# Field self-attention layers and a dense tower over gathered embeddings

A Trainium2 kernel in raw Bass, and a series of changes to it. Each change is traced through the code, then its result is given.

The batch is cut into 16 tiles of 128 rows, and each tile's attention into 24 units: three layers of eight units, each covering eight row pairs. Pool gathers embedding rows into the ring `emb` and, once they are transposed into `embT`, reshuffles them into `xs` (the Vector engine does this for the first tile). The Tensor engine forms scores and values in the PSUM tensor `SV`, transposes the softmax weights through `X0` and `X1`, accumulates attention in `Ob` and runs the dense tower in `Mb`. The Scalar engine does the exponentials and most PSUM copies, the Vector engine the maxima, sums and normalisation, and the sync engine moves half of `v_sb` to the other partitions in `v_x`. Each engine runs its own step loop, and counted semaphores such as `sv_ps`, `v_ready`, `t_ps`, `pt_ready` and `o_ps` order them.

## The reference

~~~python
import numpy as np
import jax
import jax.numpy as jnp
def _softmax(x, axis=-1):
    return jax.nn.softmax(x, axis=axis)
def _gelu(x):
    return jax.nn.gelu(x, approximate=True)
def _silu(x):
    return jax.nn.silu(x)
def _sigmoid(x):
    return jax.nn.sigmoid(x)
def _layernorm(x, axis=-1, eps=1e-05):
    m = jnp.mean(x, axis=axis, keepdims=True)
    v = jnp.var(x, axis=axis, keepdims=True)
    return (x - m) / jnp.sqrt(v + eps)
def _scatter_add(tgt, idx, src, axis=0):
    return tgt.at[idx].add(src)
def _segment_sum(src, seg, n):
    return jax.ops.segment_sum(src, seg, n)
kernel_name = 'mk_rec_standalone_d1_rec_r8_1d18ba'
def setup_inputs(seed: int=0):
    np.random.seed(seed)
    _w = jnp.asarray
    def _rec_inputs():
        import jax
        import jax.numpy as jnp
        _rk = jax.random.key(seed)
        r_X = jax.random.randint(jax.random.fold_in(_rk, 1), (2048, 39), 0, 1000, jnp.int32)
        return r_X
    r_X = _rec_inputs()
    def _L0_rec_setup():
        import jax, jax.numpy as jnp
        import numpy as np
        NUM_FIELDS = 39
        VOCAB_PER_FIELD = 1000
        EMB = 64
        HEADS = 2
        LAYERS = 3
        BATCH = 2048
        FLAT = NUM_FIELDS * EMB
        def _mhsa(x, Wq, Wk, Wv, Wr):
            B, n, D = x.shape
            dh = D // HEADS
            q = (x @ Wq).reshape(B, n, HEADS, dh)
            k = (x @ Wk).reshape(B, n, HEADS, dh)
            v = (x @ Wv).reshape(B, n, HEADS, dh)
            scores = jnp.einsum('bihd,bjhd->bhij', q, k)
            attn = jax.nn.softmax(scores, axis=-1)
            out = jnp.einsum('bhij,bjhd->bihd', attn, v).reshape(B, n, D)
            out = out + x @ Wr
            return jax.nn.relu(out)
        key = jax.random.key(seed)
        ks = jax.random.split(key, 12)
        X = jax.random.randint(ks[0], (BATCH, NUM_FIELDS), 0, VOCAB_PER_FIELD, dtype=jnp.int64 if jax.config.jax_enable_x64 else jnp.int32)
        emb_table = jax.random.normal(ks[1], (NUM_FIELDS * VOCAB_PER_FIELD, EMB), jnp.float32) * 0.05
        WQ = jax.random.normal(ks[2], (LAYERS, EMB, EMB), jnp.float32) * 0.05
        WK = jax.random.normal(ks[3], (LAYERS, EMB, EMB), jnp.float32) * 0.05
        WV = jax.random.normal(ks[4], (LAYERS, EMB, EMB), jnp.float32) * 0.05
        WR = jax.random.normal(ks[5], (LAYERS, EMB, EMB), jnp.float32) * 0.05
        W1 = jax.random.normal(ks[6], (FLAT, 512), jnp.float32) * 0.02
        b1 = jnp.zeros((512,), jnp.float32)
        W2 = jax.random.normal(ks[7], (512, 256), jnp.float32) * 0.02
        b2 = jnp.zeros((256,), jnp.float32)
        W3 = jax.random.normal(ks[8], (256, 1), jnp.float32) * 0.02
        b3 = jnp.zeros((1,), jnp.float32)
        Wlin = jax.random.normal(ks[9], (FLAT, 1), jnp.float32) * 0.02
        return {'X': X, 'emb_table': emb_table, 'WQ': WQ, 'WK': WK, 'WV': WV, 'WR': WR, 'W1': W1, 'b1': b1, 'W2': W2, 'b2': b2, 'W3': W3, 'b3': b3, 'Wlin': Wlin}
    _L0_rec_all = _L0_rec_setup()
    _L0_rec_in = {k: v for k, v in _L0_rec_all.items() if k in ('emb_table', 'WQ', 'WK', 'WV', 'WR', 'W1', 'b1', 'W2', 'b2', 'W3', 'b3', 'Wlin')}
    del _L0_rec_all
    return {'r_X': r_X, 'L0_rec_emb_table': _L0_rec_in['emb_table'], 'L0_rec_WQ': _L0_rec_in['WQ'], 'L0_rec_WK': _L0_rec_in['WK'], 'L0_rec_WV': _L0_rec_in['WV'], 'L0_rec_WR': _L0_rec_in['WR'], 'L0_rec_W1': _L0_rec_in['W1'], 'L0_rec_b1': _L0_rec_in['b1'], 'L0_rec_W2': _L0_rec_in['W2'], 'L0_rec_b2': _L0_rec_in['b2'], 'L0_rec_W3': _L0_rec_in['W3'], 'L0_rec_b3': _L0_rec_in['b3'], 'L0_rec_Wlin': _L0_rec_in['Wlin']}
def reference(r_X, L0_rec_emb_table, L0_rec_WQ, L0_rec_WK, L0_rec_WV, L0_rec_WR, L0_rec_W1, L0_rec_b1, L0_rec_W2, L0_rec_b2, L0_rec_W3, L0_rec_b3, L0_rec_Wlin):
    import jax
    import jax.numpy as jnp
    def _L0_rec_ref(X, emb_table, WQ, WK, WV, WR, W1, b1, W2, b2, W3, b3, Wlin):
        import jax, jax.numpy as jnp
        import numpy as np
        NUM_FIELDS = 39
        VOCAB_PER_FIELD = 1000
        EMB = 64
        HEADS = 2
        LAYERS = 3
        BATCH = 2048
        FLAT = NUM_FIELDS * EMB
        def _mhsa(x, Wq, Wk, Wv, Wr):
            B, n, D = x.shape
            dh = D // HEADS
            q = (x @ Wq).reshape(B, n, HEADS, dh)
            k = (x @ Wk).reshape(B, n, HEADS, dh)
            v = (x @ Wv).reshape(B, n, HEADS, dh)
            scores = jnp.einsum('bihd,bjhd->bhij', q, k)
            attn = jax.nn.softmax(scores, axis=-1)
            out = jnp.einsum('bhij,bjhd->bihd', attn, v).reshape(B, n, D)
            out = out + x @ Wr
            return jax.nn.relu(out)
        offsets = jnp.arange(NUM_FIELDS, dtype=X.dtype) * VOCAB_PER_FIELD
        embed_x = emb_table[X + offsets[None, :]]
        att = embed_x
        for i in range(LAYERS):
            att = _mhsa(att, WQ[i], WK[i], WV[i], WR[i])
        B = att.shape[0]
        att_output = jax.nn.relu(att.reshape(B, FLAT) @ Wlin)
        h = embed_x.reshape(B, FLAT)
        h = jax.nn.relu(h @ W1 + b1)
        h = jax.nn.relu(h @ W2 + b2)
        dnn_output = jax.nn.relu(h @ W3 + b3)
        return jax.nn.sigmoid(att_output + dnn_output)
    y = _L0_rec_ref(r_X, L0_rec_emb_table, L0_rec_WQ, L0_rec_WK, L0_rec_WV, L0_rec_WR, L0_rec_W1, L0_rec_b1, L0_rec_W2, L0_rec_b2, L0_rec_W3, L0_rec_b3, L0_rec_Wlin)
    return y
_drawn_inputs = setup_inputs
def setup_inputs(seed=0):
    import zlib
    import numpy as np
    out = dict(_drawn_inputs(seed))
    spreads = {'L0_rec_b1': (0.0, 0.8), 'L0_rec_b2': (0.0, 0.8)}
    factors = {'L0_rec_emb_table': 8.0,
     'L0_rec_WQ': 8.0,
     'L0_rec_WK': 8.0,
     'L0_rec_WV': 8.0,
     'L0_rec_WR': 8.0,
     'L0_rec_W1': 8.0,
     'L0_rec_W2': 8.0,
     'L0_rec_W3': 8.0,
     'L0_rec_Wlin': 8.0}
    for name, (base, spread) in spreads.items():
        noise = np.random.default_rng([zlib.crc32(name.encode()), seed]).standard_normal(out[name].shape)
        drawn = base * np.exp(spread * noise) if base else spread * noise
        out[name] = jnp.asarray(drawn.astype(out[name].dtype))
    for name, factor in factors.items():
        out[name] = (out[name] * factor).astype(out[name].dtype)
    return out
~~~

## The kernel

This version passes the check below.

~~~python
import itertools
from contextlib import ExitStack
import concourse.bass as bass
from concourse import mybir
F32 = mybir.dt.float32
F32R = mybir.dt.float32r
I32 = mybir.dt.int32
ALU = mybir.AluOpType
ACTF = mybir.ActivationFunctionType
AX = mybir.AxisListType
def autoint(nc, X, table, WQ, WK, WV, WR, W1, b1, W2, b2, W3, b3, Wlin, out):
    BATCH, F = X.shape
    VOCAB = table.shape[0] // F
    D = table.shape[1]
    L = WQ.shape[0]
    H = 2
    DH = D // H
    N1, N2 = W1.shape[1], W2.shape[1]
    TB = 128
    TILES = BATCH // TB
    NP = TB // 2
    UP = 8
    C = UP * F
    UL = NP // UP
    NU = L * UL
    TOTAL = TILES * NU
    XC = NP * F
    FC = (F + 1) // 2
    LASTW = (F - 2 * (FC - 1)) * D
    BK = 4
    NB = FC // BK
    ER = 10
    HF = H * F
    FOLDS = (F - 1).bit_length()
    KR = 64 + F
    W = 512
    KC = N1 // 128
    EAT = W - TB
    G = UP
    SR = 256
    YR = HF + D
    VS = 3
    PS = 2
    XS = 5
    EXP_AT, PV_AT, NEW_AT = 1, 2, 3
    LEAD = 2
    STEPS = TOTAL + NEW_AT + 1
    H1T_AT = FC - 1
    L2_PARTS = [range(0, KC // 2)] + [range(c, c + 1) for c in range(KC // 2, KC)]
    L2_AT = H1T_AT + 1
    CONVERT_AHEAD = 2
    CR = 3
    WS = 4
    L2_LAST = L2_AT + len(L2_PARTS) - 1
    SUM_AT = 0
    W3_AT = 2
    NEXT = 17
    FIELDS_AT = [2, 2, 2, 2, 2, 2, 2, 2, 1, 2, 0, 2, 0, 2, 2, 0, 2, 2, 2, 0, 2, 2, 2, 2]
    FIRST_FIELDS_AT = [10] + 9 * [2] + [1, 2, 1, 2, 2, 1, 2]
    SHUFFLE_AT = {8: 0, 10: 1, 12: 2, 15: 3, 19: 4}
    LAG = NU - NEXT
    GATHERED = list(itertools.accumulate(FIELDS_AT[NEXT:] + FIELDS_AT[:NEXT]))
    FIRST_GATHERED = list(itertools.accumulate(FIRST_FIELDS_AT))
    def chunk_steps(gathered, first, start):
        steps = []
        for n in range(FC):
            ready = first + next(i for i, done in enumerate(gathered) if done >= min(2 * n + 2, F)) + 1
            steps.append(max(ready, steps[-1] + 1 if steps else start))
        return steps
    CHUNK_STEPS = chunk_steps(GATHERED, -LAG, -3)
    FIRST_CHUNK_STEPS = chunk_steps(FIRST_GATHERED, 0, 0)
    def chunk_at(s):
        if s in FIRST_CHUNK_STEPS:
            return 1, FIRST_CHUNK_STEPS.index(s)
        for t in (s // NU + 1, s // NU + 2):
            at = s - (t - 1) * NU
            if 1 < t < TILES and at in CHUNK_STEPS:
                return t, CHUNK_STEPS.index(at)
        return None
    def fields_at(s):
        if s < len(FIRST_GATHERED):
            return 1, range(FIRST_GATHERED[s] - FIRST_FIELDS_AT[s], FIRST_GATHERED[s])
        t, i = (s + LAG) // NU + 1, (s + LAG) % NU
        n = FIELDS_AT[s % NU]
        return (t, range(GATHERED[i] - n, GATHERED[i])) if 1 < t < TILES else (t, range(0))
    ctx = ExitStack()
    with ctx:
        def sb(name, shape, dt=F32):
            return ctx.enter_context(nc.sbuf_tensor(name, shape, dt))
        def bank(name):
            return ctx.enter_context(nc.psum_tensor(name, [128, W], F32))
        def sem(name):
            return ctx.enter_context(nc.semaphore(name))
        ident = sb("ident", [128, 128])
        ones_c = sb("ones_c", [128, 1])
        w_hi = sb("w_hi", [128, L, 3 * 128], F32R)
        w_lo = sb("w_lo", [128, L, 3 * 128], F32R)
        w1_hi = sb("w1_hi", [128, FC, N1], F32R)
        w1_lo = sb("w1_lo", [128, FC, N1], F32R)
        w2 = sb("w2", [128, KC, N2])
        b1_b = sb("b1_b", [128, N1])
        b2_b = sb("b2_b", [128, N2])
        w3_b = sb("w3_b", [128, N2])
        b3_b = sb("b3_b", [128, 1])
        wl_in = sb("wl_in", [F, 2, D])
        wl = sb("wl", [128, F])
        idx_in = sb("idx_in", [128, TILES, F], I32)
        f_off = sb("f_off", [128, F], I32)
        idx_t = sb("idx_t", [128, 2, F], I32)
        emb = sb("emb", [128, ER, 2 * D])
        embT = sb("embT", [128, 2, FC, TB])
        c_hi = sb("c_hi", [128, CR, TB], F32R)
        c_lo = sb("c_lo", [128, CR, TB], F32R)
        xs = sb("xs", [128, 2, XC])
        w1_in = xs[:, 1, 0:WS * N1].rearrange("q (s n) -> q s n", n=N1)
        x_hi = sb("x_hi", [128, XS, C], F32R)
        x_lo = sb("x_lo", [128, XS, C], F32R)
        w_all = embT[:, 1].rearrange("q c b -> q (c b)")[:, 0:L * (3 * 128 + D)].rearrange("q (l c) -> q l c", l=L)
        yv = sb("yv", [128, L, UP, YR])
        v_sb = sb("v_sb", [KR, VS, H, G, DH])
        v_x = sb("v_x", [KR, VS, G, DH])
        mx = sb("mx", [KR, G, H])
        sd = sb("sd", [KR, G, H, F])
        pe_sb = sd
        den = sb("den", [KR, G, H])
        rd = sb("rd", [KR, G, H])
        pn = sb("pn", [KR, PS, G, H, F])
        pt = sb("pt", [KR, 2, G, F])
        red = sb("red", [128, TILES * NP])
        w_in = red[0:D, 0:2 * L * D].rearrange("q (k d) -> q k d", d=D)
        wT = red[0:D, 2 * L * D:4 * L * D].rearrange("q (k d) -> q k d", d=D)
        h1 = sb("h1", [128, N1])
        h1T = sb("h1T", [128, KC, 128])
        h2 = sb("h2", [128, N2])
        h2w = sb("h2w", [128, N2])
        dnn = sb("dnn", [128, TILES])
        att_o = sb("att_o", [128, TILES])
        dnn_o = sb("dnn_o", [128, TILES])
        tot = sb("tot", [128, TILES])
        y_out = sb("y_out", [TILES, 128])
        X0, X1, Ob, Mb = (bank(n) for n in ("X0", "X1", "Ob", "Mb"))
        XB = [X0, X1]
        SV = ctx.enter_context(nc.psum_tensor("SV", [128, 4 * W], F32))
        sv_regions = SV[0:KR, :].rearrange("q (g w) -> q g w", w=SR)
        sv_scores = sv_regions[:, :, 0:HF].rearrange("q g (h f) -> q g h f", f=F)
        sv_values = sv_regions[:, :, HF:HF + D].rearrange("q g (h c) -> q h g c", c=DH)
        ld_w = sem("ld_w")
        ld_i = sem("ld_i")
        ld_d = sem("ld_d")
        pre_pool = sem("pre_pool")
        pre_dve = sem("pre_dve")
        pre_pe = sem("pre_pe")
        weights_ready = sem("weights_ready")
        ld_w1 = [sem(f"ld_w1_{k}") for k in range(WS)]
        w1_hi_ready = sem("w1_hi_ready")
        w1_lo_ready = sem("w1_lo_ready")
        c_hi_ready = sem("c_hi_ready")
        c_lo_ready = sem("c_lo_ready")
        idx_ready = sem("idx_ready")
        idx_copied = sem("idx_copied")
        gathered = [sem(f"gathered{k}") for k in range(2 * ER)]
        first_tr_ps = sem("first_tr_ps")
        first_embT = sem("first_embT")
        tr_ps = sem("tr_ps")
        embT_ready = sem("embT_ready")
        shuffled = sem("shuffled")
        l1_ps = sem("l1_ps")
        h1_ready = sem("h1_ready")
        h1T_ps = sem("h1T_ps")
        h1T_ready = sem("h1T_ready")
        l2_ps = sem("l2_ps")
        h2_ready = sem("h2_ready")
        h2w_ready = sem("h2w_ready")
        lin_mult = sem("lin_mult")
        lin_sum = sem("lin_sum")
        dchain = sem("dchain")
        xh_ready = sem("xh_ready")
        xl_ready = sem("xl_ready")
        y_ps = sem("y_ps")
        y_ready = sem("y_ready")
        sv_ps = sem("sv_ps")
        v_ready = sem("v_ready")
        v_moved = [sem(f"v_moved{k}") for k in range(VS)]
        mx_ready = sem("mx_ready")
        sd_ready = sem("sd_ready")
        e_ready = sem("e_ready")
        den_ready = sem("den_ready")
        rd_ready = sem("rd_ready")
        pn_ready = sem("pn_ready")
        t_ps = sem("t_ps")
        pt_ready = sem("pt_ready")
        o_ps = sem("o_ps")
        x_new = sem("x_new")
        fin_pe = sem("fin_pe")
        fin_dve = sem("fin_dve")
        fin_act = sem("fin_act")
        stored = sem("stored")
        LD_W = 16 * (2 + 2 * L + 2 * L + 2)
        LD_D = 16 * 5
        block = ctx.enter_context(nc.Block())
        def regions(j):
            return slice(j * (G // 2), (j + 1) * (G // 2))
        def landed(eng, t, f):
            at = f % (2 * ER)
            eng.wait_ge(gathered[at], 16 * (t * len(range(at, F, 2 * ER)) + f // (2 * ER) + 1))
        def chunk_count(t, n):
            return (t - 1) * FC + n + 1
        def layer_of(u):
            return (u % NU) // UL
        def tile_step(s):
            return s // NU, s % NU
        def outputs(u):
            return u // NU * (NU - UL) + min(u % NU + 1, NU - UL)
        def last_outputs(u):
            return u // NU * UL + max(u % NU + 1 - (NU - UL), 0)
        def x_buffer(l):
            return min(l, 1)
        def weighted_outputs(u):
            return xs[:, 1, layer_cols(u)].rearrange("q (p f) -> q p f", f=F)
        def converted_at(s):
            t, n = tile_step(s + CONVERT_AHEAD + 1)
            return (t, n) if n < FC and t < TILES else None
        def chunk_embedded(eng, t, n):
            if t > 0:
                eng.wait_ge(embT_ready, chunk_count(t, n))
            else:
                eng.wait_ge(first_embT, n // BK + 1)
        def layer_cols(u):
            return slice((u % UL) * C, (u % UL + 1) * C)
        def x_pair(u, e, p):
            at = (u % UL) * C + p * F
            return xs[64 * e:64 * e + D, x_buffer(layer_of(u)), at:at + F]
        def at_least(eng, semaphore, value):
            if value > 0:
                eng.wait_ge(semaphore, value)
        @block.sync
        def _(sp):
            sp.dma_start(idx_in[:], X.rearrange("(t p) f -> p t f", p=TB)).then_inc(ld_i, 16)
            sp.dma_start(w_in[:, 0:L, :], WQ.rearrange("l d c -> d l c")).then_inc(ld_w, 16)
            sp.dma_start(w_in[:, L:2 * L, :], WK.rearrange("l d c -> d l c")).then_inc(ld_w, 16)
            sp.wait_ge(pre_pool, 1)
            for l in range(L):
                for e in range(2):
                    lo = 64 * e
                    sp.dma_start(w_all[lo:lo + D, l, 256 + lo:256 + lo + D], WR[l]).then_inc(ld_w, 16)
                    sp.dma_start(w_all[lo:lo + D, l, 384:384 + D], WV[l]).then_inc(ld_w, 16)
            for e in range(2):
                sp.dma_start(wl_in[:, e, :], Wlin.rearrange("(f d) o -> f (d o)", f=F)).then_inc(ld_w, 16)
            sp.dma_start(w2[:], W2.rearrange("(c p) n -> p c n", p=128)).then_inc(ld_d, 16)
            sp.dma_start(b1_b[:], b1[None, :].to_broadcast([128, N1])).then_inc(ld_d, 16)
            sp.dma_start(b2_b[:], b2[None, :].to_broadcast([128, N2])).then_inc(ld_d, 16)
            sp.dma_start(w3_b[:], W3.rearrange("n o -> o n").to_broadcast([128, N2])).then_inc(ld_d, 16)
            sp.dma_start(b3_b[:], b3[None, :].to_broadcast([128, 1])).then_inc(ld_d, 16)
            for n in range(FC):
                w = LASTW if n == FC - 1 else 128
                at_least(sp, w1_lo_ready, n - WS + 1)
                sp.dma_start(w1_in[0:w, n % WS, :], W1[n * 128:n * 128 + w, :]).then_inc(ld_w1[n % WS], 16)
            for u in range(TOTAL):
                sp.wait_ge(v_ready, u + 1)
                for b in range(2):
                    lo, hi = 64 * b, 64 * (1 - b)
                    sp.dma_start(v_x[hi:hi + F, u % VS, :, :], v_sb[lo:lo + F, u % VS, 1 - b, :, :]).then_inc(v_moved[u % VS], 16)
            sp.wait_ge(fin_act, 1)
            sp.dma_start(out.rearrange("(t p) o -> t (p o)", p=128), y_out[:]).then_inc(stored, 16)
            sp.wait_ge(stored, 16)
        def shuffle(eng, t, k, e, odd):
            n = BK - 1 if odd and k == NB - 1 else BK
            src = embT[64 * odd:64 * odd + D, t % 2, k * BK:k * BK + n, NP * e:NP * (e + 1)]
            dst = xs[64 * e:64 * e + D, 0, :].rearrange("q (p f) -> q f p", f=F)
            f0 = 2 * BK * k + odd
            return eng.tensor_copy(dst[:, f0:f0 + 2 * (n - 1) + 1:2, :], src)
        @block.gpsimd
        def _(pool):
            nc.gpsimd.memset(w_all, 0.0).then_inc(pre_pool, 1)
            nc.gpsimd.iota(f_off[:], pattern=[[VOCAB, F]], base=0, channel_multiplier=0).then_inc(pre_pool, 1)
            nc.gpsimd.memset(ident[:], 0.0).then_inc(pre_pool, 1)
            pool.wait_ge(pre_pool, 3)
            nc.gpsimd.affine_select(out=ident[:], in_=ident[:], compare_op=ALU.not_equal, fill=1.0, base=0,
                                    pattern=[[-1, 128]], channel_multiplier=1).then_inc(pre_pool, 1)
            def gather(t, f):
                n = f // 2
                if f == 0:
                    nc.gpsimd.tensor_copy(idx_t[:, t % 2, :], idx_in[:, t, :]).then_inc(idx_copied, 1)
                    pool.wait_ge(idx_copied, t + 1)
                before = t * FC + n - ER
                if f % 2 == 0 and 0 <= before < FC:
                    pool.wait_ge(first_tr_ps, before // BK + 1)
                elif f % 2 == 0 and before >= FC:
                    pool.wait_ge(tr_ps, before - FC + 1)
                nc.gpsimd.indirect_dma_start(
                    out=emb[:, n % ER, f % 2 * D:(f % 2 + 1) * D], out_offset=None, in_=table,
                    in_offset=bass.IndirectOffsetOnAxis(ap=idx_t[:, t % 2, f:f + 1], axis=0),
                ).then_inc(gathered[f % (2 * ER)], 16)
            def shuffle_for(t, k):
                pool.wait_ge(embT_ready, (t - 1) * FC + BK * (k + 1))
                pool.wait_ge(sv_ps, 2 * ((t - 1) * NU + UL))
                pool.wait_ge(xl_ready, (t - 1) * NU + UL)
                for e in range(2):
                    for odd in range(2):
                        pool.wait_ge(shuffled, t * NB * 4 + k * 4 + e * 2 + odd)
                        shuffle(nc.gpsimd, t, k, e, odd).then_inc(shuffled, 1)
                pool.wait_ge(shuffled, t * NB * 4 + k * 4 + 4)
            pool.wait_ge(idx_ready, 1)
            for f in range(F):
                gather(0, f)
            pool.wait_ge(first_tr_ps, NB)
            for s in range(TOTAL):
                t, ts = tile_step(s)
                at_least(pool, o_ps, s - PV_AT)
                for f in fields_at(s)[1]:
                    gather(fields_at(s)[0], f)
                shuffles = ts in SHUFFLE_AT and t + 1 < TILES
                if shuffles:
                    for back in range(min(4, s + 1)):
                        for f in fields_at(s - back)[1]:
                            landed(pool, fields_at(s - back)[0], f)
                    shuffle_for(t + 1, SHUFFLE_AT[ts])
        @block.tensor
        def _(pe):
            pe.wait_ge(pre_pool, 4)
            pe.wait_ge(ld_w, LD_W)
            for k in range(2 * L):
                nc.tensor.transpose(X0[0:D, k * D:(k + 1) * D], w_in[:, k, :], ident[0:D, 0:D])
            nc.tensor.transpose(X1[0:128, 0:F], wl_in[:].rearrange("f e d -> f (e d)"),
                                ident[0:F, 0:F]).then_inc(pre_pe, 1)
            pe.wait_ge(pre_dve, 1)
            for l in range(L):
                for h in range(H):
                    for e in range(2):
                        last = nc.tensor.matmul([Ob, Mb][h][64 * e:64 * e + D, l * D:(l + 1) * D],
                                                wT[DH * h:DH * (h + 1), L + l, :],
                                                wT[DH * h:DH * (h + 1), l, :], start=True, stop=True)
            last.then_inc(pre_pe, 1)
            pe.wait_ge(weights_ready, 1)
            pe.wait_ge(ld_d, LD_D)
            def first_embedding(k):
                at_least(pe, first_embT, k)
                for c in range(BK):
                    n = k * BK + c
                    w = LASTW if n == FC - 1 else 128
                    for f in range(2 * n, min(2 * n + 2, F)):
                        landed(pe, 0, f)
                    last = nc.tensor.transpose(Mb[0:w, c * 128:(c + 1) * 128], emb[:, n % ER, 0:w], ident[:])
                last.then_inc(first_tr_ps, 1)
            def embedding(t, n, alone):
                w = LASTW if n == FC - 1 else 128
                for f in range(2 * n, min(2 * n + 2, F)):
                    landed(pe, t, f)
                at_least(pe, embT_ready, chunk_count(t, n) - 1)
                nc.tensor.matmul(Ob[0:w, EAT:EAT + TB], emb[:, n % ER, 0:w], ident[:], start=alone, stop=True,
                                 is_transpose=True, skip_group_check=True).then_inc(tr_ps, 1)
            def first_layer(t, n):
                i = t * FC + n
                pe.wait_ge(c_lo_ready, i + 1)
                if n == 0:
                    at_least(pe, h2_ready, t)
                nc.tensor.matmul(Mb[:], c_lo[:, i % CR, :], w1_hi[:, n, :], start=(n == 0), stop=False)
                nc.tensor.matmul(Mb[:], c_hi[:, i % CR, :], w1_lo[:, n, :], start=False, stop=False)
                return nc.tensor.matmul(Mb[:], c_hi[:, i % CR, :], w1_hi[:, n, :], start=False, stop=(n == FC - 1))
            def dense(t, s):
                if s < FC - 1:
                    last = first_layer(t, s + 1)
                    if s == FC - 2:
                        last.then_inc(l1_ps, 1)
                elif s == H1T_AT:
                    pe.wait_ge(h1_ready, t + 1)
                    for c in range(KC):
                        last = nc.tensor.transpose(Mb[:, c * 128:(c + 1) * 128], h1[:, c * 128:(c + 1) * 128], ident[:])
                    last.then_inc(h1T_ps, 1)
                elif s <= L2_LAST:
                    pe.wait_ge(h1T_ready, t + 1)
                    for c in L2_PARTS[s - L2_AT]:
                        last = nc.tensor.matmul(Mb[:, 0:N2], h1T[:, c, :], w2[:, c, :], start=(c == 0), stop=(c == KC - 1))
                    if s == L2_LAST:
                        last.then_inc(l2_ps, 1)
                elif t + 1 < TILES:
                    first_layer(t + 1, 0)
            def product(out_ps, l, at, slot):
                nc.tensor.matmul(out_ps, w_hi[:, l, at:at + 128], x_lo[:, slot, :], start=True, stop=False)
                nc.tensor.matmul(out_ps, w_lo[:, l, at:at + 128], x_hi[:, slot, :], start=False, stop=False)
                return nc.tensor.matmul(out_ps, w_hi[:, l, at:at + 128], x_hi[:, slot, :], start=False, stop=True)
            def transposes(u):
                for g in range(G):
                    for b, h in ((0, 0), (1, 1), (0, 1), (1, 0)):
                        lo, po = 64 * b, 64 * h
                        last = nc.tensor.matmul(XB[b][po:po + F, g * F:(g + 1) * F], pn[lo:lo + F, u % PS, g, h, :],
                                                ident[lo:lo + F, lo:lo + F], start=True, stop=True, skip_group_check=True)
                last.then_inc(t_ps, 1)
            def scores(u):
                l = layer_of(u)
                for j in range(2):
                    if j == 0:
                        at_least(pe, v_ready, u)
                    for pp in range(2):
                        for e, b in ((0, 0), (1, 1), (0, 1), (1, 0)):
                            p = 4 * j + 2 * pp + b
                            at = ((2 * j + e) * 2 + pp) * SR
                            last = nc.tensor.matmul(SV[64 * b:64 * b + F, at:at + YR], x_pair(u, e, p),
                                                    yv[64 * e:64 * e + D, l, p, :],
                                                    start=True, stop=True, skip_group_check=True)
                    last.then_inc(sv_ps, 1)
            def attended(u):
                pe.wait_ge(v_moved[u % VS], 32 * (u // VS + 1))
                pe.wait_ge(pt_ready, 2 * u + 1)
                for p in itertools.chain(range(0, UP, 2), range(1, UP, 2)):
                    j, pp, b = p // 4, p % 4 // 2, p % 2
                    if p == 1:
                        pe.wait_ge(pt_ready, 2 * u + 2)
                    for e in range(2):
                        g = (2 * j + e) * 2 + pp
                        for h in range(H):
                            lo, po = 64 * h, 64 * e + DH * h
                            v = v_sb[lo:lo + F, u % VS, h, g, :] if b == h else v_x[lo:lo + F, u % VS, g, :]
                            last = nc.tensor.matmul(Ob[po:po + DH, p * F:(p + 1) * F], v, pt[lo:lo + F, b, g, :],
                                                    start=False, stop=True, skip_group_check=True)
                last.then_inc(o_ps, 1)
            for k in range(NB):
                first_embedding(k)
            pe.wait_ge(first_embT, NB)
            pe.wait_ge(w1_lo_ready, FC)
            first_layer(0, 0)
            for s in range(STEPS):
                t, ts = tile_step(s)
                u = s - PV_AT
                if s < TOTAL:
                    pe.wait_ge(xl_ready, s + 1)
                    for h in range(H):
                        at_least(pe, pt_ready, 2 * (u - 1) + h + 1)
                        product(XB[h][:, 0:C], layer_of(s), h * 128, s % XS).then_inc(y_ps, 1)
                    dense(t, ts)
                if 0 < u <= TOTAL:
                    if layer_of(u - 1) == L - 1:
                        pe.wait_ge(lin_mult, last_outputs(u - 1))
                    else:
                        pe.wait_ge(x_new, outputs(u - 1))
                if 0 <= u < TOTAL:
                    if chunk_at(s - 1):
                        pe.wait_ge(embT_ready, chunk_count(*chunk_at(s - 1)))
                    product(Ob[:, 0:C], layer_of(u), 256, u % XS)
                if chunk_at(s):
                    embedding(*chunk_at(s), u < 0)
                if 0 <= u < TOTAL:
                    pe.wait_ge(pn_ready, u + 1)
                    pe.wait_ge(y_ready, min(2 * s + 2, 2 * TOTAL))
                    transposes(u)
                if s < TOTAL:
                    pe.wait_ge(y_ready, 2 * s + 2)
                    scores(s)
                if 0 <= u < TOTAL:
                    attended(u)
            pe.wait_ge(lin_sum, TILES * UL)
            for t in range(TILES):
                for e in range(2):
                    lo = 64 * e
                    last = nc.tensor.matmul(X0[lo:lo + NP, t:t + 1], red[lo:lo + D, t * NP:(t + 1) * NP],
                                            ones_c[lo:lo + D, :], start=True, stop=True)
            last.then_inc(fin_pe, 1)
            pe.wait_ge(fin_dve, 2)
            nc.tensor.transpose(X1[0:TILES, 0:128], tot[:], ident[:]).then_inc(fin_pe, 1)
        @block.scalar
        def _(act):
            def first_embedding(k):
                act.wait_ge(first_tr_ps, k + 1)
                n = BK - 1 if k == NB - 1 else BK
                last = nc.scalar.copy(embT[:, 0, k * BK:k * BK + n, :].rearrange("q c b -> q (c b)"), Mb[:, 0:n * 128])
                if n < BK:
                    last = nc.scalar.copy(embT[0:LASTW, 0, k * BK + n, :], Mb[0:LASTW, n * 128:])
                last.then_inc(first_embT, 1)
            def evacuate_embedding(t, n):
                w = LASTW if n == FC - 1 else 128
                act.wait_ge(tr_ps, chunk_count(t, n))
                nc.scalar.copy(embT[0:w, t % 2, n, :], Ob[0:w, EAT:EAT + TB]).then_inc(embT_ready, 1)
            def split_high(u):
                if u % NU < UL:
                    act.wait_ge(shuffled, (u // NU + 1) * NB * 4)
                else:
                    act.wait_ge(x_new, outputs(u - UL))
                at_least(act, o_ps, u - XS + 1)
                nc.scalar.copy(x_hi[:, u % XS, :], xs[:, x_buffer(layer_of(u)), layer_cols(u)]).then_inc(xh_ready, 1)
            def convert_high(t, n):
                i = t * FC + n
                w = LASTW if n == FC - 1 else 128
                chunk_embedded(act, t, n)
                if i >= CR:
                    at_least(act, o_ps, (i - CR) // FC * NU + (i - CR) % FC - PV_AT)
                    act.wait_ge(c_lo_ready, i - CR + 1)
                nc.scalar.copy(c_hi[0:w, i % CR, :], embT[0:w, t % 2, n, :]).then_inc(c_hi_ready, 1)
            act.wait_ge(weights_ready, 1)
            for k in range(NB):
                for n in range(k * BK, (k + 1) * BK):
                    w = LASTW if n == FC - 1 else 128
                    act.wait_ge(ld_w1[n % WS], 16 * (n // WS + 1))
                    nc.scalar.copy(w1_hi[0:w, n, :], w1_in[0:w, n % WS, :]).then_inc(w1_hi_ready, 1)
                first_embedding(k)
                if k == 0:
                    for n in range(CONVERT_AHEAD + 1):
                        convert_high(0, n)
            for u in range(LEAD):
                split_high(u)
            for s in range(STEPS):
                t, ts = tile_step(s)
                u = s - NEW_AT
                if 0 <= u < TOTAL and layer_of(u) < L - 1:
                    act.wait_ge(o_ps, u + 1)
                    if layer_of(u) == 0:
                        at_least(act, lin_sum, (u // NU - 1) * UL + u % UL + 1)
                    nc.scalar.activation(xs[:, 1, layer_cols(u)], Ob[:, 0:C], ACTF.Relu).then_inc(x_new, 1)
                if chunk_at(s - 1):
                    at_least(act, o_ps, s - PV_AT)
                    evacuate_embedding(*chunk_at(s - 1))
                if s + LEAD < TOTAL:
                    split_high(s + LEAD)
                if s < TOTAL:
                    at_least(act, sv_ps, 2 * s)
                    for h in range(H):
                        act.wait_ge(y_ps, 2 * s + h + 1)
                        nc.scalar.copy(yv[:, layer_of(s), :, h * F:(h + 1) * F],
                                       XB[h][:, 0:C].rearrange("q (p f) -> q p f", f=F)).then_inc(y_ready, 1)
                u = s - EXP_AT
                if 0 <= u < TOTAL:
                    at_least(act, pn_ready, u)
                    act.wait_ge(sd_ready, 2 * u + 2)
                    nc.scalar.activation(pe_sb[:], sd[:], ACTF.Exp).then_inc(e_ready, 1)
                    at_least(act, o_ps, u - VS + 1)
                    nc.scalar.copy(v_sb[:, u % VS, :, :, :], sv_values).then_inc(v_ready, 1)
                if s < TOTAL and ts == H1T_AT:
                    act.wait_ge(h1T_ps, t + 1)
                    nc.scalar.activation(h1T[:].rearrange("q k b -> q (k b)"), Mb[:], ACTF.Relu).then_inc(h1T_ready, 1)
                u = s - PV_AT
                if 0 <= u < TOTAL:
                    at_least(act, o_ps, u)
                    act.wait_ge(t_ps, u + 1)
                    for b in range(2):
                        nc.scalar.copy(pt[:, b, :, :].rearrange("q g f -> q (g f)"),
                                       XB[b][0:KR, 0:C]).then_inc(pt_ready, 1)
                if converted_at(s):
                    convert_high(*converted_at(s))
            act.wait_ge(fin_pe, 2)
            nc.scalar.activation(y_out[:], X1[0:TILES, 0:128], ACTF.Sigmoid).then_inc(fin_act, 1)
        @block.vector
        def _(dve):
            nc.vector.memset(SV[:], 0.0)
            nc.vector.memset(ones_c[:], 1.0)
            nc.vector.memset(w1_hi[LASTW:, FC - 1, :].bitcast(F32), 0.0)
            nc.vector.memset(w1_lo[LASTW:, FC - 1, :].bitcast(F32), 0.0)
            dve.wait_ge(ld_i, 16)
            dve.wait_ge(pre_pool, 2)
            nc.vector.tensor_tensor(idx_in[:], idx_in[:],
                                    f_off[:, None, :].to_broadcast([128, TILES, F]), ALU.add).then_inc(idx_ready, 1)
            dve.wait_ge(pre_pe, 1)
            nc.vector.tensor_copy(wl[:], X1[:, 0:F])
            nc.vector.tensor_copy(red[0:D, 2 * L * D:4 * L * D], X0[0:D, 0:2 * L * D]).then_inc(pre_dve, 1)
            for l in range(L):
                nc.vector.tensor_copy(yv[:, l, :, HF:YR], w_all[:, l:l + 1, 384:384 + D].to_broadcast([128, UP, D]))
            dve.wait_ge(pre_pe, 2)
            for e in range(2):
                lo = 64 * e
                for h in range(H):
                    last = nc.vector.tensor_copy(
                        w_all[lo:lo + D, :, h * 128 + lo:h * 128 + lo + D],
                        [Ob, Mb][h][lo:lo + D, 0:L * D].rearrange("q (l d) -> q l d", l=L))
            last.then_inc(dchain, 1)
            dve.wait_ge(dchain, 1)
            nc.vector.tensor_copy(w_hi[:], w_all[:, :, 0:384]).then_inc(dchain, 1)
            dve.wait_ge(dchain, 2)
            nc.vector.tensor_tensor(w_lo[:], w_all[:, :, 0:384], w_hi[:], ALU.subtract).then_inc(weights_ready, 1)
            dve.wait_ge(ld_d, LD_D)
            def split_low(u):
                dve.wait_ge(xh_ready, u + 1)
                nc.vector.tensor_tensor(x_lo[:, u % XS, :], xs[:, x_buffer(layer_of(u)), layer_cols(u)], x_hi[:, u % XS, :],
                                        ALU.subtract).then_inc(xl_ready, 1)
            def convert_low(t, n):
                i = t * FC + n
                w = LASTW if n == FC - 1 else 128
                dve.wait_ge(c_hi_ready, i + 1)
                nc.vector.tensor_tensor(c_lo[0:w, i % CR, :], embT[0:w, t % 2, n, :], c_hi[0:w, i % CR, :],
                                        ALU.subtract).then_inc(c_lo_ready, 1)
            for k in range(NB):
                for n in range(k * BK, (k + 1) * BK):
                    w = LASTW if n == FC - 1 else 128
                    dve.wait_ge(w1_hi_ready, n + 1)
                    nc.vector.tensor_tensor(w1_lo[0:w, n, :], w1_in[0:w, n % WS, :], w1_hi[0:w, n, :],
                                            ALU.subtract).then_inc(w1_lo_ready, 1)
                dve.wait_ge(first_embT, k + 1)
                if k == 0:
                    for n in range(CONVERT_AHEAD + 1):
                        convert_low(0, n)
                for e in range(2):
                    for odd in range(2):
                        shuffle(nc.vector, 0, k, e, odd).then_inc(shuffled, 1)
            for u in range(LEAD):
                split_low(u)
            def weighted(u):
                dve.wait_ge(o_ps, u + 1)
                if chunk_at(u + PV_AT):
                    dve.wait_ge(embT_ready, chunk_count(*chunk_at(u + PV_AT)))
                nc.vector.scalar_tensor_tensor(out=weighted_outputs(u),
                                               in0=Ob[:, 0:C].rearrange("q (p f) -> q p f", f=F), scalar=0.0,
                                               in1=wl[:, None, :].to_broadcast([128, UP, F]),
                                               op0=ALU.max, op1=ALU.mult).then_inc(lin_mult, 1)
            def summed(u):
                dve.wait_ge(lin_mult, last_outputs(u))
                at = u // NU * NP + u % UL * UP
                nc.vector.tensor_reduce(red[:, at:at + UP], weighted_outputs(u),
                                        AX.X, ALU.add).then_inc(lin_sum, 1)
            def dense_output(t):
                dve.wait_ge(h2_ready, t + 1)
                nc.vector.scalar_tensor_tensor(out=h2w[:], in0=h2[:], scalar=0.0, in1=w3_b[:],
                                               op0=ALU.max, op1=ALU.mult).then_inc(h2w_ready, 1)
                dve.wait_ge(h2w_ready, t + 1)
                nc.vector.tensor_reduce(dnn[:, t:t + 1], h2w[:], AX.X, ALU.add)
            for s in range(TOTAL):
                t, ts = tile_step(s)
                for j in range(2):
                    dve.wait_ge(sv_ps, 2 * s + j + 1)
                    nc.vector.tensor_reduce(mx[:, regions(j), :], sv_scores[:, regions(j)], AX.X, ALU.max).then_inc(mx_ready, 1)
                at_least(dve, e_ready, s)
                for j in range(2):
                    gs = regions(j)
                    dve.wait_ge(mx_ready, 2 * s + j + 1)
                    nc.vector.tensor_tensor(sd[:, gs], sv_scores[:, gs],
                                            mx[:, gs, :, None].to_broadcast([KR, G // 2, H, F]),
                                            ALU.subtract).then_inc(sd_ready, 1)
                u = s - PV_AT
                if u >= 0 and layer_of(u) == L - 1:
                    weighted(u)
                if s + LEAD < TOTAL:
                    split_low(s + LEAD)
                if converted_at(s):
                    convert_low(*converted_at(s))
                if t > 0 and 0 <= ts - SUM_AT < UL:
                    summed(t * NU - UL + ts - SUM_AT)
                if u >= TOTAL - UL:
                    summed(u)
                dve.wait_ge(e_ready, s + 1)
                nc.vector.tensor_reduce(den[:], pe_sb[:], AX.X, ALU.add).then_inc(den_ready, 1)
                dve.wait_ge(den_ready, s + 1)
                nc.vector.reciprocal(rd[:], den[:]).then_inc(rd_ready, 1)
                dve.wait_ge(rd_ready, s + 1)
                at_least(dve, t_ps, s - PS + 1)
                nc.vector.tensor_tensor(pn[:, s % PS], pe_sb[:], rd[:, :, :, None].to_broadcast([KR, G, H, F]),
                                        ALU.mult).then_inc(pn_ready, 1)
                if ts == H1T_AT - 2:
                    dve.wait_ge(l1_ps, t + 1)
                    nc.vector.tensor_tensor(h1[:], Mb[:], b1_b[:], ALU.add).then_inc(h1_ready, 1)
                if ts == L2_LAST - 1:
                    dve.wait_ge(l2_ps, t + 1)
                    nc.vector.tensor_tensor(h2[:], Mb[:, 0:N2], b2_b[:], ALU.add).then_inc(h2_ready, 1)
                if ts == W3_AT and t > 0:
                    dense_output(t - 1)
            dense_output(TILES - 1)
            for u in range(TOTAL - PV_AT, TOTAL):
                weighted(u)
                summed(u)
            dve.wait_ge(fin_pe, 1)
            nc.vector.tensor_scalar(att_o[:], X0[:, 0:TILES], 0.0, None, ALU.max)
            nc.vector.tensor_scalar(dnn_o[:], dnn[:], b3_b[:, 0:1], 0.0, ALU.add, ALU.max).then_inc(fin_dve, 1)
            dve.wait_ge(fin_dve, 1)
            nc.vector.tensor_tensor(tot[:], att_o[:], dnn_o[:], ALU.add).then_inc(fin_dve, 1)
_INS = ["r_X", "L0_rec_emb_table", "L0_rec_WQ", "L0_rec_WK", "L0_rec_WV", "L0_rec_WR", "L0_rec_W1", "L0_rec_b1",
        "L0_rec_W2", "L0_rec_b2", "L0_rec_W3", "L0_rec_b3", "L0_rec_Wlin"]
def kernel(**inputs):
    import numpy as np
    import concourse.bacc as bacc
    from concourse.bass_utils import run_bass_kernel_spmd
    nc = bacc.Bacc("TRN2", target_bir_lowering=False, num_devices=1)
    arrays, args = {}, []
    for name in _INS:
        a = np.ascontiguousarray(inputs[name])
        arrays[name] = a
        args.append(nc.dram_tensor(name, a.shape, mybir.dt.from_np(a.dtype), kind="ExternalInput").ap())
    out = nc.dram_tensor("y", (inputs["r_X"].shape[0], 1), F32, kind="ExternalOutput").ap()
    autoint(nc, *args, out)
    r = run_bass_kernel_spmd(nc, [arrays], core_ids=[0])
    return r.results[0]["y"]
~~~

## The check

Each version is built for the chip and then run in the instruction-level simulator with its race detector on. The run must end, and the outputs must be finite and agree with the reference within bounds. A version can fail by a data race (a PSUM bank conflict among them), a semaphore race, a deadlock, NaN or inf, wrong values, a read of memory that it has not written, or a refusal by the build. The simulator fills memory that was never written with NaN and refuses most reads of bytes that still belong to an earlier tile.

## Change 1, to the kernel above

~~~diff
--- before.py
+++ after.py
@@ -277,6 +277,7 @@
             pool.wait_ge(pre_pool, 3)
             nc.gpsimd.affine_select(out=ident[:], in_=ident[:], compare_op=ALU.not_equal, fill=1.0, base=0,
                                     pattern=[[-1, 128]], channel_multiplier=1).then_inc(pre_pool, 1)
+            nc.gpsimd.memset(pn[:], 0.0).then_inc(pre_pool, 1)
             def gather(t, f):
                 n = f // 2
                 if f == 0:
@@ -317,7 +318,7 @@
                     shuffle_for(t + 1, SHUFFLE_AT[ts])
         @block.tensor
         def _(pe):
-            pe.wait_ge(pre_pool, 4)
+            pe.wait_ge(pre_pool, 5)
             pe.wait_ge(ld_w, LD_W)
             for k in range(2 * L):
                 nc.tensor.transpose(X0[0:D, k * D:(k + 1) * D], w_in[:, k, :], ident[0:D, 0:D])
~~~

The change adds a Pool memset of all of `pn` to zero, counted on `pre_pool`, and raises the Tensor engine's opening wait on `pre_pool` from 4 to 5. Two things are to be checked: whether the memset of `pn` is ordered before the Vector engine's first write of `pn`, and whether `pre_pool` at 5 implies that `affine_select` has finished `ident`.

Five Pool instructions now raise `pre_pool` by 1 each: the memset of `w_all`, the `iota` into `f_off`, the memset of `ident`, `affine_select`, and the memset of `pn`. The Vector engine writes `pn` only in its step loop, behind `dve.wait_ge(sv_ps, 2 * s + j + 1)` and `dve.wait_ge(rd_ready, s + 1)`. At step 0 the `sv_ps` counts come from `scores(0)`, which stands on the Tensor queue behind `pe.wait_ge(pre_pool, 5)`. The memset has therefore finished before the Vector engine sees its first scores, and so before it writes `pn[:, 0]`.

No other instruction adds to `pre_pool`, so its largest value is 5 and reaching it takes all five increments. A count of 5 thus contains the increment of `affine_select`, whatever order the last two instructions finish in, and the Tensor engine's first use of `ident` follows that wait. The memset waits for nothing beyond `pool.wait_ge(pre_pool, 3)`, which the first three instructions meet, so the count of 5 is reached.

Verdict: it passes the check.

Result: the version passed the check.

## Change 2, to the kernel above

~~~diff
--- before.py
+++ after.py
@@ -522,7 +522,8 @@
                     act.wait_ge(sd_ready, 2 * u + 2)
                     nc.scalar.activation(pe_sb[:], sd[:], ACTF.Exp).then_inc(e_ready, 1)
                     at_least(act, o_ps, u - VS + 1)
-                    nc.scalar.copy(v_sb[:, u % VS, :, :, :], sv_values).then_inc(v_ready, 1)
+                    for j in range(2):
+                        nc.scalar.copy(v_sb[:, u % VS, :, regions(j), :], sv_values[:, :, regions(j), :]).then_inc(v_ready, 1)
                 if s < TOTAL and ts == H1T_AT:
                     act.wait_ge(h1T_ps, t + 1)
                     nc.scalar.activation(h1T[:].rearrange("q k b -> q (k b)"), Mb[:], ACTF.Relu).then_inc(h1T_ready, 1)
~~~

The change splits the Scalar engine's copy of `sv_values` into `v_sb` into two copies by `regions(j)`, each of which increments `v_ready`. Two things are to be checked: whether the sync engine's wait for `v_ready` at `u + 1` implies that all of unit `u` is in `v_sb`, and whether the wait in `scores` implies that the `SV` regions it overwrites have been read.

The Scalar engine now raises `v_ready` twice per unit, after `regions(0)`, g 0 to 3, and after `regions(1)`, g 4 to 7. The sync engine still waits for `u + 1`. For unit 0 a count of 1 stands after the first copy alone, yet its DMAs read `v_sb[lo:lo + F, u % VS, 1 - b, :, :]`, all eight regions. For unit 1 a count of 2 is met by unit 0's second copy. Slot 1 is first written in Scalar step 2, behind `act.wait_ge(sd_ready, 2 * u + 2)` and so behind `scores(1)`, which itself starts only once `v_ready` is 1. The DMAs for unit 1 read bytes of `v_sb` that nothing has written.

In `scores` the only wait is at `j == 0`. `scores(1)` passes it at a count of 1, so its `j = 1` matmuls may overwrite g 4 to 7 under the second copy. That fault comes later: the sync DMAs directly follow their wait, while the Tensor engine first issues eight matmuls of `j = 0`.

Verdict: it reads memory that it has not written, or goes out of bounds.

Result: the version read memory that it had not written, or went out of bounds.

~~~text
RuntimeError: Attempt to read data for sbuf tensor v_sb (id: 30) accessed memory that's uninitialized
~~~

## Change 3, on top of change 1

~~~diff
--- before.py
+++ after.py
@@ -124,8 +124,8 @@
         pe_sb = sd
         den = sb("den", [KR, G, H])
         rd = sb("rd", [KR, G, H])
-        pn = sb("pn", [KR, PS, G, H, F])
-        pt = sb("pt", [KR, 2, G, F])
+        pn = sb("pn", [KR, PS, G, H, 64])
+        pt = sb("pt", [KR, G, 2, F])
         red = sb("red", [128, TILES * NP])
         w_in = red[0:D, 0:2 * L * D].rearrange("q (k d) -> q k d", d=D)
         wT = red[0:D, 2 * L * D:4 * L * D].rearrange("q (k d) -> q k d", d=D)
@@ -256,7 +256,7 @@
                 at_least(sp, w1_lo_ready, n - WS + 1)
                 sp.dma_start(w1_in[0:w, n % WS, :], W1[n * 128:n * 128 + w, :]).then_inc(ld_w1[n % WS], 16)
             for u in range(TOTAL):
-                sp.wait_ge(v_ready, u + 1)
+                sp.wait_ge(v_ready, 2 * (u + 1))
                 for b in range(2):
                     lo, hi = 64 * b, 64 * (1 - b)
                     sp.dma_start(v_x[hi:hi + F, u % VS, :, :], v_sb[lo:lo + F, u % VS, 1 - b, :, :]).then_inc(v_moved[u % VS], 16)
@@ -380,18 +380,16 @@
                 nc.tensor.matmul(out_ps, w_hi[:, l, at:at + 128], x_lo[:, slot, :], start=True, stop=False)
                 nc.tensor.matmul(out_ps, w_lo[:, l, at:at + 128], x_hi[:, slot, :], start=False, stop=False)
                 return nc.tensor.matmul(out_ps, w_hi[:, l, at:at + 128], x_hi[:, slot, :], start=False, stop=True)
-            def transposes(u):
-                for g in range(G):
-                    for b, h in ((0, 0), (1, 1), (0, 1), (1, 0)):
-                        lo, po = 64 * b, 64 * h
-                        last = nc.tensor.matmul(XB[b][po:po + F, g * F:(g + 1) * F], pn[lo:lo + F, u % PS, g, h, :],
-                                                ident[lo:lo + F, lo:lo + F], start=True, stop=True, skip_group_check=True)
+            def transposes(u, j):
+                for g in range(G // 2):
+                    last = nc.tensor.transpose(XB[j][0:KR, g * 128:g * 128 + KR],
+                                               pn[:, u % PS, j * (G // 2) + g, :, :].rearrange("q h f -> q (h f)")[:, 0:KR],
+                                               ident[0:KR, 0:KR])
                 last.then_inc(t_ps, 1)
             def scores(u):
                 l = layer_of(u)
                 for j in range(2):
-                    if j == 0:
-                        at_least(pe, v_ready, u)
+                    at_least(pe, v_ready, 2 * (u - 1) + j + 1)
                     for pp in range(2):
                         for e, b in ((0, 0), (1, 1), (0, 1), (1, 0)):
                             p = 4 * j + 2 * pp + b
@@ -402,17 +400,16 @@
                     last.then_inc(sv_ps, 1)
             def attended(u):
                 pe.wait_ge(v_moved[u % VS], 32 * (u // VS + 1))
-                pe.wait_ge(pt_ready, 2 * u + 1)
-                for p in itertools.chain(range(0, UP, 2), range(1, UP, 2)):
+                for p in range(UP):
                     j, pp, b = p // 4, p % 4 // 2, p % 2
-                    if p == 1:
-                        pe.wait_ge(pt_ready, 2 * u + 2)
+                    if p % 4 == 0:
+                        pe.wait_ge(pt_ready, 2 * u + j + 1)
                     for e in range(2):
                         g = (2 * j + e) * 2 + pp
                         for h in range(H):
                             lo, po = 64 * h, 64 * e + DH * h
                             v = v_sb[lo:lo + F, u % VS, h, g, :] if b == h else v_x[lo:lo + F, u % VS, g, :]
-                            last = nc.tensor.matmul(Ob[po:po + DH, p * F:(p + 1) * F], v, pt[lo:lo + F, b, g, :],
+                            last = nc.tensor.matmul(Ob[po:po + DH, p * F:(p + 1) * F], v, pt[lo:lo + F, g, b, :],
                                                     start=False, stop=True, skip_group_check=True)
                 last.then_inc(o_ps, 1)
             for k in range(NB):
@@ -442,8 +439,9 @@
                     embedding(*chunk_at(s), u < 0)
                 if 0 <= u < TOTAL:
                     pe.wait_ge(pn_ready, u + 1)
-                    pe.wait_ge(y_ready, min(2 * s + 2, 2 * TOTAL))
-                    transposes(u)
+                    for j in range(2):
+                        pe.wait_ge(y_ready, min(2 * s + j + 1, 2 * TOTAL))
+                        transposes(u, j)
                 if s < TOTAL:
                     pe.wait_ge(y_ready, 2 * s + 2)
                     scores(s)
@@ -523,17 +521,18 @@
                     act.wait_ge(sd_ready, 2 * u + 2)
                     nc.scalar.activation(pe_sb[:], sd[:], ACTF.Exp).then_inc(e_ready, 1)
                     at_least(act, o_ps, u - VS + 1)
-                    nc.scalar.copy(v_sb[:, u % VS, :, :, :], sv_values).then_inc(v_ready, 1)
+                    for j in range(2):
+                        nc.scalar.copy(v_sb[:, u % VS, :, regions(j), :], sv_values[:, :, regions(j), :]).then_inc(v_ready, 1)
                 if s < TOTAL and ts == H1T_AT:
                     act.wait_ge(h1T_ps, t + 1)
                     nc.scalar.activation(h1T[:].rearrange("q k b -> q (k b)"), Mb[:], ACTF.Relu).then_inc(h1T_ready, 1)
                 u = s - PV_AT
                 if 0 <= u < TOTAL:
                     at_least(act, o_ps, u)
-                    act.wait_ge(t_ps, u + 1)
-                    for b in range(2):
-                        nc.scalar.copy(pt[:, b, :, :].rearrange("q g f -> q (g f)"),
-                                       XB[b][0:KR, 0:C]).then_inc(pt_ready, 1)
+                    for j in range(2):
+                        act.wait_ge(t_ps, 2 * u + j + 1)
+                        nc.scalar.copy(pt[:, j * (G // 2):(j + 1) * (G // 2), :, :].rearrange("q g b f -> q (g b) f"),
+                                       XB[j][0:KR, :].rearrange("q (n f) -> q n f", f=64)[:, :, 0:F]).then_inc(pt_ready, 1)
                 if converted_at(s):
                     convert_high(*converted_at(s))
             act.wait_ge(fin_pe, 2)
@@ -638,8 +637,8 @@
                 dve.wait_ge(den_ready, s + 1)
                 nc.vector.reciprocal(rd[:], den[:]).then_inc(rd_ready, 1)
                 dve.wait_ge(rd_ready, s + 1)
-                at_least(dve, t_ps, s - PS + 1)
-                nc.vector.tensor_tensor(pn[:, s % PS], pe_sb[:], rd[:, :, :, None].to_broadcast([KR, G, H, F]),
+                at_least(dve, t_ps, 2 * (s - PS + 1))
+                nc.vector.tensor_tensor(pn[:, s % PS, :, :, 0:F], pe_sb[:], rd[:, :, :, None].to_broadcast([KR, G, H, F]),
                                         ALU.mult).then_inc(pn_ready, 1)
                 if ts == H1T_AT - 2:
                     dve.wait_ge(l1_ps, t + 1)
~~~

The change pads `pn` to 64 columns per head, transposes both heads at once into `XB[j]`, reorders `pt`, and counts `t_ps`, `pt_ready` and `v_ready` by half unit. Two things are to be checked: whether every element of `pn` that `transposes` reads has been written with a finite value, and whether `scores` overwrites each half of `SV` only after the matching `v_ready` count.

The Pool memset zeroes all of `pn`, now 64 columns per head, and the Tensor engine waits for it at `pre_pool` 5. The Vector engine then writes columns `0:F` of both heads on all 103 partitions. Partitions 39 to 63 hold zero scores from the memset of `SV`, so they get 1/39. `transposes` reads the first 103 of 128 columns: 39 weights, 25 zeros, 39 weights, all finite. Four outputs at a pitch of 128 fit in one 512-column bank. The Scalar copy takes columns 0 to 38 of each 64, all of them written. `t_ps` rises twice per unit, matching `2 * u + j + 1` and `2 * (s - PS + 1)`.

In `scores`, `at` puts `j = 0` in regions 0 to 3 and `j = 1` in regions 4 to 7, the same halves as `regions(j)`. The copies of unit `u - 1` raise `v_ready` to `2u - 1` and `2u`, exactly the two values awaited. Regions are 256 columns wide, so the halves lie in different banks. The sync engine waits for both copies, `2 * (u + 1)`.

Verdict: it passes the check.

Result: the version passed the check.

## Change 4, on top of change 3

~~~diff
--- before.py
+++ after.py
@@ -55,9 +55,10 @@
     SUM_AT = 0
     W3_AT = 2
     NEXT = 17
-    FIELDS_AT = [2, 2, 2, 2, 2, 2, 2, 2, 1, 2, 0, 2, 0, 2, 2, 0, 2, 2, 2, 0, 2, 2, 2, 2]
-    FIRST_FIELDS_AT = [10] + 9 * [2] + [1, 2, 1, 2, 2, 1, 2]
+    FIELDS_AT = [2, 2, 2, 2, 3, 2, 2, 2, 0, 2, 0, 2, 0, 2, 2, 0, 2, 2, 2, 0, 2, 2, 2, 2]
+    FIRST_FIELDS_AT = 3 * [4] + 5 * [3] + [0, 2, 0, 2, 2, 0, 2, 2, 2]
     SHUFFLE_AT = {8: 0, 10: 1, 12: 2, 15: 3, 19: 4}
+    FIRST_SHUFFLE_AT = {8: 0, 10: 1, 13: 2, 19: 3, 21: 4}
     LAG = NU - NEXT
     GATHERED = list(itertools.accumulate(FIELDS_AT[NEXT:] + FIELDS_AT[:NEXT]))
     FIRST_GATHERED = list(itertools.accumulate(FIRST_FIELDS_AT))
@@ -307,14 +308,13 @@
             pool.wait_ge(first_tr_ps, NB)
             for s in range(TOTAL):
                 t, ts = tile_step(s)
+                if s <= PV_AT:
+                    at_least(pool, sv_ps, 2 * s)
                 at_least(pool, o_ps, s - PV_AT)
                 for f in fields_at(s)[1]:
                     gather(fields_at(s)[0], f)
                 shuffles = ts in SHUFFLE_AT and t + 1 < TILES
                 if shuffles:
-                    for back in range(min(4, s + 1)):
-                        for f in fields_at(s - back)[1]:
-                            landed(pool, fields_at(s - back)[0], f)
                     shuffle_for(t + 1, SHUFFLE_AT[ts])
         @block.tensor
         def _(pe):
~~~

The change redistributes the gathers over steps, adds the table `FIRST_SHUFFLE_AT`, adds an early Pool wait on `sv_ps`, and drops the `landed` waits before `shuffle_for`. Two things are to be checked: whether the remaining waits order each shuffle and each reuse of `emb` and `idx_t` without `landed`, and whether every Pool wait can be met without a gather that Pool issues later.

`gather` keeps its `first_tr_ps` and `tr_ps` waits for `emb`, and tile 2's copy into `idx_t` follows tile 0's gathers through `pool.wait_ge(first_tr_ps, NB)`. The shuffle differs. By step 8, 12 + 15 = 27 gathers of tile 1 are issued. Pool's furthest waits, `sv_ps` at 16 and `o_ps` at 6, come from Tensor step 7, which embeds chunk 6, so fields 0 to 13 have landed. Field 14 belongs to chunk 7, in step 8.

The shuffle with `e = 0`, `odd = 1` reads `embT` partitions 64 to 127 for outputs on 0 to 63, so core 0 reads 64 to 79. Core 4, which owns those partitions, reads `idx_t` there for field 14's gather. The Trainium skill's GPSIMD page says consecutive Pool instructions are no barrier between Q7 cores. Two cores reading the same 16 partitions at once can corrupt data, and no wait separates these.

No Pool wait needs a later gather: the shuffle at step 19 needs `embT_ready` at 20, and field 38 is issued at step 16. The unordered shuffle alone decides.

Verdict: it fails with a data race.

Result: the version failed with a data race.

~~~text
RaceCondition: Serialization hazard (Pool instruction with Q7 core 4 reading SBUF partitions 64-79 then Pool instruction with Q7 core 0 reading SBUF partitions 64-79): the earlier instruction completes at semaphore $131 >= 48 and engine Pool has only waited for $131 >= 32 when the current instruction issues; two Q7 cores both reading, or both writing, the same 16 SBUF partitions at the same time can corrupt data and hang the Pool engine (seen on trn2 hardware). Make the Pool engine wait for the earlier instruction's completion before it issues the current one.
Earlier instruction:
[cut]
~~~

## Change 5, on top of change 3

~~~diff
--- before.py
+++ after.py
@@ -256,7 +256,7 @@
                 at_least(sp, w1_lo_ready, n - WS + 1)
                 sp.dma_start(w1_in[0:w, n % WS, :], W1[n * 128:n * 128 + w, :]).then_inc(ld_w1[n % WS], 16)
             for u in range(TOTAL):
-                sp.wait_ge(v_ready, 2 * (u + 1))
+                sp.wait_ge(v_ready, u + 1)
                 for b in range(2):
                     lo, hi = 64 * b, 64 * (1 - b)
                     sp.dma_start(v_x[hi:hi + F, u % VS, :, :], v_sb[lo:lo + F, u % VS, 1 - b, :, :]).then_inc(v_moved[u % VS], 16)
@@ -389,7 +389,8 @@
             def scores(u):
                 l = layer_of(u)
                 for j in range(2):
-                    at_least(pe, v_ready, 2 * (u - 1) + j + 1)
+                    if j == 0:
+                        at_least(pe, v_ready, u)
                     for pp in range(2):
                         for e, b in ((0, 0), (1, 1), (0, 1), (1, 0)):
                             p = 4 * j + 2 * pp + b
@@ -521,8 +522,7 @@
                     act.wait_ge(sd_ready, 2 * u + 2)
                     nc.scalar.activation(pe_sb[:], sd[:], ACTF.Exp).then_inc(e_ready, 1)
                     at_least(act, o_ps, u - VS + 1)
-                    for j in range(2):
-                        nc.scalar.copy(v_sb[:, u % VS, :, regions(j), :], sv_values[:, :, regions(j), :]).then_inc(v_ready, 1)
+                    nc.scalar.copy(v_sb[:, u % VS, :, :, :], sv_values).then_inc(v_ready, 1)
                 if s < TOTAL and ts == H1T_AT:
                     act.wait_ge(h1T_ps, t + 1)
                     nc.scalar.activation(h1T[:].rearrange("q k b -> q (k b)"), Mb[:], ACTF.Relu).then_inc(h1T_ready, 1)
~~~

The change returns the copy of `sv_values` into `v_sb` to one instruction with one `v_ready` increment per unit, and restores the waits in the sync engine and `scores` to match. Two things are to be checked: whether `v_ready` at `u + 1` implies that all of unit `u` is in `v_sb`, and whether one wait at `j == 0` protects both halves of `SV`.

One instruction, `nc.scalar.copy(v_sb[:, u % VS, :, :, :], sv_values)`, moves both heads and all eight regions of a unit. It alone raises `v_ready`, once per unit and in unit order on a strict FIFO queue. A count of `u + 1` therefore means that the copies of units 0 to `u` have completed. Each copy stands behind `act.wait_ge(sd_ready, 2 * u + 2)`, which the Vector engine raises after `sv_ps` reached `2u + 2`, so both halves of `SV` held unit `u`. The sync DMAs read eight regions that are all written.

`scores(u)` issues 16 matmuls, eight into regions 0 to 3 and eight into regions 4 to 7, and the wait for `v_ready` at `u` precedes the first. The `j = 1` matmuls follow on the same queue, so they are held too. That count says unit `u - 1` has been copied from all eight regions. The same copy had waited for `sd_ready` at `2u`, so the Vector engine's reads of those scores are also over.

Verdict: it passes the check.

Result: the version passed the check.

## Change 6, on top of change 3

~~~diff
--- before.py
+++ after.py
@@ -55,9 +55,10 @@
     SUM_AT = 0
     W3_AT = 2
     NEXT = 17
-    FIELDS_AT = [2, 2, 2, 2, 2, 2, 2, 2, 1, 2, 0, 2, 0, 2, 2, 0, 2, 2, 2, 0, 2, 2, 2, 2]
-    FIRST_FIELDS_AT = [10] + 9 * [2] + [1, 2, 1, 2, 2, 1, 2]
+    FIELDS_AT = [2, 2, 2, 2, 3, 2, 2, 2, 0, 2, 0, 2, 0, 2, 2, 0, 2, 2, 2, 0, 2, 2, 2, 2]
+    FIRST_FIELDS_AT = 3 * [4] + 5 * [3] + [0, 2, 0, 2, 2, 0, 2, 2, 2]
     SHUFFLE_AT = {8: 0, 10: 1, 12: 2, 15: 3, 19: 4}
+    FIRST_SHUFFLE_AT = {8: 0, 10: 1, 13: 2, 19: 3, 21: 4}
     LAG = NU - NEXT
     GATHERED = list(itertools.accumulate(FIELDS_AT[NEXT:] + FIELDS_AT[:NEXT]))
     FIRST_GATHERED = list(itertools.accumulate(FIRST_FIELDS_AT))
@@ -310,12 +311,12 @@
                 at_least(pool, o_ps, s - PV_AT)
                 for f in fields_at(s)[1]:
                     gather(fields_at(s)[0], f)
-                shuffles = ts in SHUFFLE_AT and t + 1 < TILES
-                if shuffles:
+                shuffle_at = SHUFFLE_AT if t else FIRST_SHUFFLE_AT
+                if ts in shuffle_at and t + 1 < TILES:
                     for back in range(min(4, s + 1)):
                         for f in fields_at(s - back)[1]:
                             landed(pool, fields_at(s - back)[0], f)
-                    shuffle_for(t + 1, SHUFFLE_AT[ts])
+                    shuffle_for(t + 1, shuffle_at[ts])
         @block.tensor
         def _(pe):
             pe.wait_ge(pre_pool, 5)
~~~

The change redistributes the gathers over steps and gives tile 0 its own shuffle steps through `FIRST_SHUFFLE_AT`, keeping the `landed` waits. Two things are to be checked: whether the new field tables gather each field once, before its chunk step and after its `emb` slot is free, and whether the shuffles at steps 19 and 21 complete without a circular wait through `embT_ready`, `shuffled` and `split_high`.

`FIRST_FIELDS_AT` has 17 entries summing to 12 + 15 + 12 = 39, and `FIELDS_AT` sums to 39 over 24 steps, so each field is gathered once. `chunk_steps` places each chunk past the step that gathers its fields; tile 1's chunk n falls on step n + 1. A slot of `emb` returns after ten chunks: field 20, at step 5, waits for `tr_ps` at 1, given in Tensor step 1, and field 26, at step 7, waits for 4, given in step 4.

At step 19 `shuffle_for(1, 3)` needs `embT_ready` at 16: chunk 15, transposed in step 16 and copied in Scalar step 17. At step 21 `shuffle_for(1, 4)` needs 20: chunk 19, transposed in step 20 and copied in Scalar step 21, with field 38 issued at step 16. `split_high(24)` needs `shuffled` at 40, but it stands in Scalar step 22, behind that copy. Tensor step 21 embeds tile 2's chunk 0, whose fields Pool issued at step 17. No wait depends on itself. Before every shuffle `landed` still waits for the latest gather that Pool has issued. The Trainium skill's GPSIMD page says that a Q7 core starts the next instruction when it has finished its share of the one before, so the reads of `idx_t` for older gathers, such as field 14's before the shuffle at step 8, are over too.

Verdict: it passes the check.

Result: the version passed the check.
